# A change to a kernel

A Trainium2 kernel in raw Bass. Each change is traced through the code before it is run; then its result is given, and at the end why.

## The inputs

From the reference program:

~~~python
kernel_name = 'mk_flamingo_gated_d1_seqx_r8_d7d812'
~~~

The reference program's inputs, by name, type and shape:

~~~text
x: float32 [4, 256, 256]
ctx_2048: float32 [4, 256, 256]
g_xattn: float32 [1]
g_ffn: float32 [1]
L0_xattn_Wq: float32 [256, 256]
L0_xattn_bq: float32 [256]
L0_xattn_Wkv: float32 [256, 512]
L0_xattn_bkv: float32 [512]
L0_xattn_Wp: float32 [256, 256]
L0_xattn_bp: float32 [256]
L0_ffn_lut: float32 [16]
L0_ffn_gate_idx: int32 [688, 256]
L0_ffn_up_idx: int32 [688, 256]
L0_ffn_down_idx: int32 [256, 688]
~~~

## The kernel

This version passes the check below.

~~~python
import concourse.bass as bass
from concourse import mybir
from contextlib import ExitStack
import math
def gated_cross_attention_and_lut_ffn(
    nc: bass.Bass,
    x: bass.AP,
    ctxT: bass.AP,
    g_xattn: bass.AP,
    g_ffn: bass.AP,
    Wq: bass.AP,
    bq: bass.AP,
    Wkv: bass.AP,
    bkv: bass.AP,
    bvT: bass.AP,
    Wp: bass.AP,
    bp: bass.AP,
    lut: bass.AP,
    idx: bass.AP,
    group: bass.AP,
    out: bass.AP,
):
    fp32, fp16, bf16 = mybir.dt.float32, mybir.dt.float16, mybir.dt.bfloat16
    u8, u16, i32, u32 = mybir.dt.uint8, mybir.dt.uint16, mybir.dt.int32, mybir.dt.uint32
    ALU = mybir.AluOpType
    ACT = mybir.ActivationFunctionType
    AX = mybir.AxisListType
    P = 128
    C = x.shape[1]
    TOK = x.shape[0]
    KEYS = ctxT.shape[1]
    H = 16
    D = C // H
    CC = C // P
    NT = TOK // P
    KT_ = KEYS // P
    PAIRS = H // 2
    HALF = 512
    PACK = 4
    BLK = KEYS // (P * PACK)
    MATS = idx.shape[0]
    IR = 16
    VG = P // IR
    F = idx.shape[1] * idx.shape[2] // C
    FCH = -(-F // P)
    FR = F - (FCH - 1) * P
    FB = 2
    FG = FCH // FB
    LUT = lut.shape[0] * lut.shape[1]
    VP = LUT // VG
    IC = F * C // IR
    GS = F // IR
    PG = 6
    JG = 8
    PIECES = [(m, a, min(PG, GS - a), P) for m in range(2) for a in range(0, GS, PG)] + \
             [(2, (f, j), JG, P if f < FCH - 1 else FR) for f in range(FCH) for j in range(0, C // IR, JG)]
    NP = len(PIECES)
    HOTS = 2
    NB = 4
    ROUND = 1.5 * 2.0 ** 23
    QMAX, PMAX, SMIN = 127.0, 255.0, 1e-8
    EPS = 1e-5
    LAG = 3
    with ExitStack() as ctx:
        def sb(name, shape, dt):
            return ctx.enter_context(nc.sbuf_tensor(name, shape, dt))
        def pb(name, shape, dt):
            return ctx.enter_context(nc.psum_tensor(name, shape, dt))
        def sem(name):
            return ctx.enter_context(nc.semaphore(name))
        x_sb = sb("x_sb", [P, NT, C], fp32)
        ctxT_sb = sb("ctxT_sb", [P, CC, KEYS], fp32)
        wq_sb = sb("wq_sb", [P, CC, C], fp32)
        wkv_sb = sb("wkv_sb", [P, CC, 2 * C], fp32)
        wp_sb = sb("wp_sb", [P, CC, C], fp32)
        bq_sb = sb("bq_sb", [P, C], fp32)
        bk_sb = sb("bk_sb", [P, C], fp32)
        bp_sb = sb("bp_sb", [P, C], fp32)
        bv_sb = sb("bv_sb", [P, CC], fp32)
        gates = sb("gates", [P, 2], fp32)
        entry = sb("entry", [P, VP], fp32)
        group_sb = sb("group_sb", [P, VP], fp32)
        idx_sb = sb("idx_sb", [P, F * C // P], i32)
        idx16 = sb("idx16", [P, F * C // P], bf16)
        spread = [sb(f"spread{i}", [P, IC], bf16) for i in range(2)]
        ident = sb("ident", [P, P], fp32)
        ident16 = sb("ident16", [P, P], fp16)
        identb = sb("identb", [P, P], bf16)
        tg = sb("tg", [P, 2], fp32)
        tg2h = sb("tg2h", [P, 1], fp32)
        xn = sb("xn", [P, NT, C], fp32)
        stats1 = sb("stats1", [P, NT, 6], fp32)
        mv1 = sb("mv1", [P, NT, 2], fp32)
        std1 = sb("std1", [P, NT], fp32)
        rstd1 = sb("rstd1", [P, NT], fp32)
        shift1 = sb("shift1", [P, NT], fp32)
        keysT = sb("keysT", [P, PAIRS, KEYS], fp16)
        vT = sb("vT", [P, CC, KEYS], fp32)
        vTint = sb("vTint", [P, CC, KEYS], bf16)
        vint = sb("vint", [P, BLK * PACK, C], bf16)
        vmax = sb("vmax", [P, CC], fp32)
        vscale = sb("vscale", [P, CC], fp32)
        vinv = sb("vinv", [P, CC], fp32)
        wg = sb("wg", [P, CC, FCH * P], fp32)
        wu = sb("wu", [P, CC, FCH * P], fp32)
        wd = sb("wd", [P, FCH, C], fp32)
        hot = [[sb(f"hot{i}{v}", [P, PG * C], bf16) for v in range(VP)] for i in range(HOTS)]
        same_row = sb("same_row", [P, IR], fp32)
        entry_hi = sb("entry_hi", [P, VP, 3], bf16)
        entry_rest = sb("entry_rest", [P, VP, 2], fp32)
        pickers = sb("pickers", [P, VP, 3, IR], bf16)
        z = sb("z", [P, 2 * C], fp32)
        zmax = sb("zmax", [P, 2 * H], fp32)
        zscale = sb("zscale", [P, 2 * H], fp32)
        zinv = sb("zinv", [P, 2 * H], fp32)
        zdiv = sb("zdiv", [P, 2 * C], fp32)
        zq = sb("zq", [P, 2 * C], fp32)
        kparts = [sb(f"kparts{i}", [P, 2 * H, 4, D], fp16) for i in range(2)]
        qparts = sb("qparts", [P, H, 4, D], fp16)
        xnT = sb("xnT", [P, NT, C], fp32)
        queriesT = [sb(f"queriesT{i}", [P, H, P], fp16) for i in range(2)]
        psum_of_exp = [sb(f"psum_of_exp{i}", [P, H], fp32) for i in range(2)]
        rsum = sb("rsum", [P, H], fp32)
        onorm = sb("onorm", [P, C], fp32)
        oT = sb("oT", [P, CC, P], fp32)
        x1 = [sb(f"x1_{i}", [P, C], fp32) for i in range(2)]
        stats2 = sb("stats2", [P, 6], fp32)
        mv2 = sb("mv2", [P, 2], fp32)
        vare = sb("vare", [P, 1], fp32)
        half_bits = sb("half_bits", [P, 1], i32)
        rs = [sb(f"rs{i}", [P, 1], fp32) for i in range(2)]
        nt1 = sb("nt1", [P, 1], fp32)
        nt2 = sb("nt2", [P, 1], fp32)
        yn = sb("yn", [P, C], fp32)
        yT = sb("yT", [P, CC, P], fp32)
        th = sb("th", [P, FB * P], fp32)
        hT = sb("hT", [P, FCH * P], fp32)
        negmax = [sb(f"negmax{i}", [P, 1], fp32) for i in range(2)]
        ebias = [sb(f"ebias{i}", [P, 1], fp32) for i in range(2)]
        p8 = [sb(f"p8_{i}", [P, KEYS], u8) for i in range(2)]
        p8T = [sb(f"p8T{i}", [P, BLK * P], u32) for i in range(NB)]
        probsT = [sb(f"probsT{i}", [P, BLK, P, PACK], bf16) for i in range(NB)]
        S = [pb(f"S{i}", [P, KEYS], fp32) for i in range(2)]
        PT = pb("PT", [P, HALF], fp32)
        O = pb("O", [P, HALF], fp32)
        W = [pb(f"W{i}", [P, HALF], fp32) for i in range(2)]
        names = """in_wk in_wv in_x in_wq in_small in_entry in_wp
            consts zero_rows gates_ready bp_scaled xbias_ready
            stats_ready std_ready rstd_ready xn_step xn_ready xnT_ready xnT_stored
            kproj_ready k_step khi_ready klo_ready kparts_ready kT_ready kT_stored
            vproj_ready vT_ready v_step vint_ready vtr_ready vint_stored
            idx16_ready entry_step pickers_ready hot_ready weights_ready weights_stored cleared
            qproj_ready q_step quant_step qparts_ready qT_ready qT_stored
            scores_ready max_ready bias_ready probs_ready pT_ready pT_stored probsT_ready pv_ready
            o_step onorm_ready oT_stored attn_ready x1_ready ln_step yn_ready yT_stored
            gate_up_ready tanh_ready silu_step h_ready down_ready res_ready stored0 stored1""".split()
        s = {n: sem(n) for n in names}
        in_ctx = [sem(f"in_ctx{c}") for c in range(2)]
        in_idx = [sem(f"in_idx{m}") for m in range(MATS)]
        kept = [sem(f"kept{m}") for m in range(MATS)]
        in_spread = [sem(f"in_spread{m}") for m in range(MATS)]
        idx_dram = nc.dram_tensor("idx_dram", [MATS, IR, IC], bf16, kind="Internal").ap()
        block = ctx.enter_context(nc.Block())
        QP, QBIAS, QMAX_AT, QSCALE, QUANT, QT_ = 2, 3, 4, 5, 4, 8
        ON, OT, PROJ, X1, YT = 3, 4, 5, 6, 15
        GU = {0: 0, 1: 1, 3: 2, 4: 3, 7: 4, 9: 5}
        TANH = {1: 0, 4: 1, 9: 2}
        SILU = {2: 0, 5: 1, 10: 2}
        DOWN = {11: (0, 1), 12: (2, 3), 13: (4, 5)}
        RES = 14
        NORM = {(7, 1): 0, (14, 1): 14}
        NORM.update({(8 + i // 2, i % 2): 1 + i for i in range(13)})
        LN = 14
        DVE_COPIES = (0, 8, 10, 12)
        def hot_piece(u):
            return u + HOTS if u + HOTS < NP else None
        def lut_piece(u):
            return u + 1 if u + 1 < NP else None
        def bcast(a, n):
            return a.rearrange("(o n) -> o n", o=1).broadcast_to([P, n])
        @block.sync
        def _(sp):
            for c in range(2):
                keys = slice(c * HALF, (c + 1) * HALF)
                sp.dma_start(ctxT_sb[:, :, keys], ctxT.rearrange("(k p) n -> p k n", p=P)[:, :, keys]).then_inc(in_ctx[c], 16)
                if c == 0:
                    sp.dma_start(x_sb[:, :, :], x.rearrange("(t p) c -> p t c", p=P)).then_inc(s["in_x"], 16)
            sp.dma_start(idx_sb[:, :], idx[0, :, :]).then_inc(in_idx[0], 16)
            sp.dma_start(group_sb[:, :], group).then_inc(s["in_entry"], 16)
            for g in range(VG):
                sp.dma_start(entry[g * IR:(g + 1) * IR, :],
                             lut[g:g + 1, :].broadcast_to([IR, VP])).then_inc(s["in_entry"], 16)
            for m in range(MATS):
                sp.wait_ge(s["idx16_ready"], m + 1)
                if m + 1 < MATS:
                    sp.dma_start(idx_sb[:, :], idx[m + 1, :, :]).then_inc(in_idx[m + 1], 16)
                sp.dma_start(idx_dram[m, :, :].rearrange("a b -> (a b)").rearrange("(p n) -> p n", p=P),
                             idx16[:, :]).then_inc(kept[m], 16)
                sp.wait_ge(kept[m], 16)
                if m >= 2:
                    sp.wait_ge(s["hot_ready"], len([q for q in PIECES if q[0] <= m - 2]))
                for v in range(VG):
                    sp.dma_start(spread[m % 2][v * IR:(v + 1) * IR, :], idx_dram[m, :, :]).then_inc(in_spread[m], 16)
            for t in range(NT):
                sp.wait_ge(s["res_ready"], t + 1)
                sp.dma_start(out[t * P:(t + 1) * P, :], x1[t % 2][:, :]).then_inc(s[f"stored{t % 2}"], 16)
            for i in range(2):
                sp.wait_ge(s[f"stored{i}"], 16 * (NT // 2))
        @block.gpsimd
        def _(pool):
            for m in (ident, ident16, identb):
                pool.memset(m[:, :], 1.0).then_inc(s["consts"], 1)
            pool.wait_ge(s["consts"], 3)
            for m in (ident, ident16, identb):
                pool.affine_select(out=m[:, :], in_=m[:, :], compare_op=ALU.is_equal, fill=0.0, base=0,
                                   pattern=[[-1, P]], channel_multiplier=1).then_inc(s["consts"], 1)
            for q in queriesT:
                pool.memset(q[:, :, :], 0.0).then_inc(s["zero_rows"], 1)
            def indices_to_16_bits(m):
                pool.wait_ge(in_idx[m], 16)
                if m:
                    pool.wait_ge(kept[m - 1], 16)
                pool.tensor_scalar(idx16[:, :], idx_sb[:, :], 1.0, 0.0, ALU.mult, ALU.add).then_inc(s["idx16_ready"], 1)
            def repeat_lower_part(b):
                pool.wait_ge(s["klo_ready"], b + 1)
                pool.tensor_scalar(kparts[b % 2][:, :, 3, :], kparts[b % 2][:, :, 1, :], 1.0, 0.0, ALU.mult, ALU.add).then_inc(s["kparts_ready"], 1)
            indices_to_16_bits(0)
            repeat_lower_part(0)
            indices_to_16_bits(1)
            repeat_lower_part(1)
            indices_to_16_bits(2)
            repeat_lower_part(2)
            repeat_lower_part(3)
            pool.memset(wd[:, FCH - 1, :], 0.0).then_inc(s["cleared"], 1)
            pool.memset(wg[:, :, F:], 0.0).then_inc(s["cleared"], 1)
            pool.memset(wu[:, :, F:], 0.0).then_inc(s["cleared"], 1)
            def quantise_q(n, step):
                heads = lambda a: a[:, 0:C].rearrange("p (h d) -> p h d", h=H)
                wide = lambda a: a[:, 0:H].unsqueeze(2).broadcast_to([P, H, D])
                k = 6 * n
                if step == 0:
                    pool.wait_ge(s["q_step"], 4 * n + 4)
                    pool.tensor_tensor(heads(zdiv), heads(z), wide(zinv), ALU.mult).then_inc(s["quant_step"], 1)
                    pool.wait_ge(s["quant_step"], k + 1)
                    pool.tensor_scalar(zdiv[:, 0:C], zdiv[:, 0:C], 1.0, ROUND, ALU.mult, ALU.add).then_inc(s["quant_step"], 1)
                if step == 1:
                    pool.wait_ge(s["quant_step"], k + 2)
                    pool.tensor_scalar(zdiv[:, 0:C], zdiv[:, 0:C], -ROUND, 1.0, ALU.add, ALU.mult).then_inc(s["quant_step"], 1)
                    pool.wait_ge(s["quant_step"], k + 3)
                    pool.tensor_tensor(heads(zq), heads(zdiv), wide(zscale), ALU.mult).then_inc(s["quant_step"], 1)
                if step == 2:
                    pool.wait_ge(s["quant_step"], k + 4)
                    if n:
                        pool.wait_ge(s["qT_ready"], n)
                    pool.tensor_scalar(qparts[:, :, 0:2, :], heads(zq).unsqueeze(2).broadcast_to([P, H, 2, D]),
                                       1.0, 0.0, ALU.mult, ALU.add).then_inc(s["quant_step"], 1)
                    pool.wait_ge(s["quant_step"], k + 5)
                    pool.tensor_tensor(qparts[:, :, 2, :], heads(zq), qparts[:, :, 0, :], ALU.subtract).then_inc(s["quant_step"], 1)
                    pool.wait_ge(s["quant_step"], k + 6)
                    pool.tensor_scalar(qparts[:, :, 3, :], qparts[:, :, 2, :], 1.0, 0.0, ALU.mult, ALU.add).then_inc(s["qparts_ready"], 1)
            def beside(t, h):
                if t == 0 and h < NT:
                    pool.tensor_tensor(x_sb[:, h, :], x_sb[:, h, :], bp_sb[:, :], ALU.add).then_inc(s["xbias_ready"], 1)
                if t + 1 < NT and QUANT <= h < QUANT + 3:
                    quantise_q(t + 1, h - QUANT)
            for k in range(3):
                quantise_q(0, k)
            pool.wait_ge(s["gates_ready"], 1)
            pool.tensor_scalar(bp_sb[:, :], bp_sb[:, :], tg[:, 0:1], 0.0, ALU.mult, ALU.add).then_inc(s["bp_scaled"], 1)
            pool.wait_ge(s["bp_scaled"], 1)
            pool.wait_ge(s["xn_ready"], NT)
            for u in range(NT * H):
                pool.wait_ge(s["pT_stored"], u + 1)
                if u >= NB:
                    pool.wait_ge(s["pv_ready"], u - NB + 1)
                pool.tensor_scalar(probsT[u % NB][:, :, :, :].rearrange("p a b c -> p (a b c)"),
                                   p8T[u % NB][:, :].bitcast(u8), 1.0, 0.0, ALU.mult, ALU.add).then_inc(s["probsT_ready"], 1)
                beside(*divmod(u, H))
        @block.scalar
        def _(act):
            act.dma_start(wkv_sb[:, :, 0:C], Wkv.rearrange("(k p) n -> p k n", p=P)[:, :, 0:C]).then_inc(s["in_wk"], 16)
            act.dma_start(wkv_sb[:, :, C:2 * C], Wkv.rearrange("(k p) n -> p k n", p=P)[:, :, C:2 * C]).then_inc(s["in_wv"], 16)
            act.dma_start(bk_sb[:, :], bcast(bkv[0:C], C)).then_inc(s["in_small"], 16)
            act.dma_start(bv_sb[:, :], bvT).then_inc(s["in_small"], 16)
            act.dma_start(bq_sb[:, :], bcast(bq, C)).then_inc(s["in_small"], 16)
            act.dma_start(bp_sb[:, :], bcast(bp, C)).then_inc(s["in_small"], 16)
            act.dma_start(gates[:, 0:1], bcast(g_xattn, 1)).then_inc(s["in_small"], 16)
            act.dma_start(gates[:, 1:2], bcast(g_ffn, 1)).then_inc(s["in_small"], 16)
            act.dma_start(wq_sb[:, :, :], Wq.rearrange("(k p) n -> p k n", p=P)).then_inc(s["in_wq"], 16)
            act.dma_start(wp_sb[:, :, :], Wp.rearrange("(k p) n -> p k n", p=P)).then_inc(s["in_wp"], 16)
            def first_part(b):
                act.wait_ge(s["k_step"], 7 * (b + 1))
                if b >= 2:
                    act.wait_ge(s["kT_ready"], 2 * (b - 1))
                nc.scalar.copy(kparts[b % 2][:, :, 0:4:2, :],
                               zq[:, :].rearrange("p (h d) -> p h d", d=D).unsqueeze(2).broadcast_to([P, 2 * H, 2, D])).then_inc(s["khi_ready"], 1)
            def store_kT(j):
                act.wait_ge(s["kT_ready"], j + 1)
                source = (PT, O)[j % 2][:, :]
                nc.scalar.copy(keysT[:, :, j * P:(j + 1) * P].bitcast(fp32),
                               source.rearrange("p (a b) -> p a b", a=PAIRS)).then_inc(s["kT_stored"], 1)
            def store_vT(m):
                act.wait_ge(s["vproj_ready"], m + 1)
                nc.scalar.activation(vT[:, m, :], S[m][:, :], ACT.Identity, bias=bv_sb[:, m:m + 1]).then_inc(s["vT_ready"], 1)
            def norm_x(tiles):
                for t in tiles:
                    nc.scalar.activation(xn[:, t, :], x_sb[:, t, :], ACT.Identity, scale=rstd1[:, t:t + 1],
                                         bias=shift1[:, t:t + 1]).then_inc(s["xn_ready"], 1)
            def store_xnT(i):
                act.wait_ge(s["xnT_ready"], i + 1)
                nc.scalar.copy(xnT[:, i * NT // 2:(i + 1) * NT // 2, :].rearrange("p a b -> p (a b)"), S[i][:, :]).then_inc(s["xnT_stored"], 1)
            act.wait_ge(s["stats_ready"], 1)
            nc.scalar.activation(std1[:, :], mv1[:, :, 1], ACT.Sqrt).then_inc(s["std_ready"], 1)
            act.wait_ge(s["in_small"], 16 * 6)
            nc.scalar.activation(tg[:, :], gates[:, :], ACT.Tanh).then_inc(s["gates_ready"], 1)
            first_part(0)
            act.wait_ge(s["rstd_ready"], 2)
            store_vT(0)
            norm_x(range(0, NT // 2))
            first_part(1)
            store_vT(1)
            norm_x(range(NT // 2, NT))
            store_kT(0)
            store_kT(1)
            first_part(2)
            store_kT(2)
            store_kT(3)
            store_xnT(0)
            store_xnT(1)
            first_part(3)
            for j in range(4, KT_):
                store_kT(j)
            def store_qT(n):
                act.wait_ge(s["qT_ready"], n + 1)
                act.wait_ge(s["zero_rows"], 2)
                if n >= 2:
                    act.wait_ge(s["scores_ready"], (n - 1) * H)
                q = queriesT[n % 2]
                for e in range(2):
                    rows = slice(64 * e, 64 * e + 64)
                    nc.scalar.copy(q[rows, :, :].rearrange("p (a e) b -> p a e b", e=2)[:, :, e, :].bitcast(fp32),
                                   W[1][rows, :].rearrange("p (a b) -> p a b", a=PAIRS)).then_inc(s["qT_stored"], 1)
            def exp_unit(u, t, h):
                act.wait_ge(s["bias_ready"], u + 1)
                if u >= 2:
                    act.wait_ge(s["pT_ready"], u - 1)
                nc.scalar.activation(p8[u % 2][:, :], S[u % 2][:, :], ACT.Exp, bias=ebias[u % 2][:, :],
                                     accum_out=psum_of_exp[t % 2][:, h:h + 1]).then_inc(s["probs_ready"], 1)
            def store_pT(u):
                if u >= 2 * H and u % H in DVE_COPIES:
                    return
                act.wait_ge(s["pT_ready"], u + 1)
                if u >= NB:
                    act.wait_ge(s["probsT_ready"], u - NB + 1)
                nc.scalar.copy(p8T[u % NB][:, :].bitcast(u16), PT[:, 0:BLK * P].bitcast(u16)).then_inc(s["pT_stored"], 1)
            def store_weights(i):
                act.wait_ge(s["weights_ready"], i + 1)
                if i == 0:
                    act.wait_ge(s["cleared"], 3)
                m, at, n, rows = PIECES[i]
                piece = W[0][0:rows, :]
                if m < 2:
                    target = (wg, wu)[m][:, :, at * IR:(at + n) * IR]
                    piece = piece[:, 0:CC * n * IR].rearrange("p (k o) -> p k o", k=CC)
                else:
                    f, j = at
                    piece, target = piece[:, 0:n * IR], wd[0:rows, f, j * IR:(j + n) * IR]
                nc.scalar.copy(target, piece).then_inc(s["weights_stored"], 1)
            def transposed(p, h):
                return (p + 1) * H + h if p + 1 < NT else NT * H + (1 if h == OT else 2)
            def store_oT(p):
                act.wait_ge(s["pT_ready"], transposed(p, OT))
                for m in range(CC):
                    nc.scalar.mul(oT[:, m, :], PT[:, C + m * P:C + (m + 1) * P], vscale[:, m:m + 1]).then_inc(s["oT_stored"], 1)
            def store_yT(p):
                act.wait_ge(s["pT_ready"], transposed(p, YT))
                nc.scalar.copy(yT[:, :, :].rearrange("p a b -> p (a b)"), PT[:, C:2 * C]).then_inc(s["yT_stored"], 1)
            def tanh_gate(p, g):
                n = FG * p + g
                act.wait_ge(s["gate_up_ready"], n + 1)
                if n:
                    act.wait_ge(s["h_ready"], n)
                nc.scalar.activation(th[:, :], W[0][:, 0:FB * P], ACT.Tanh, scale=0.5).then_inc(s["tanh_ready"], 1)
            def beside(t, h):
                if t < NT and lut_piece(t * H + h) is not None:
                    store_weights(lut_piece(t * H + h))
                if t + 1 < NT and h == QT_:
                    store_qT(t + 1)
                if 1 <= t <= NT:
                    if h == OT:
                        store_oT(t - 1)
                    if h == YT:
                        store_yT(t - 1)
                if t >= 2 and h in TANH:
                    tanh_gate(t - 2, TANH[h])
            for m in range(CC):
                act.wait_ge(s["vtr_ready"], m + 1)
                nc.scalar.copy(vint[:, :, m * P:(m + 1) * P].bitcast(fp32),
                               S[m][:, 0:HALF].rearrange("p (a b) -> p a b", a=BLK * PACK)).then_inc(s["vint_stored"], 1)
            store_qT(0)
            store_weights(0)
            for t in range(NT):
                for h in range(H):
                    u = t * H + h
                    exp_unit(u, t, h)
                    if u:
                        store_pT(u - 1)
                    beside(t, h)
            store_pT(NT * H - 1)
            for t in (NT, NT + 1):
                for h in range(H):
                    beside(t, h)
        @block.vector
        def _(dve):
            def chain(ins, sm, n):
                ins.then_inc(s[sm], 1)
                dve.wait_ge(s[sm], n)
            def heads(a):
                return a.rearrange("p (h d) -> p h d", d=D)
            def second_part(b):
                dve.wait_ge(s["khi_ready"], b + 1)
                nc.vector.tensor_tensor(kparts[b % 2][:, :, 1, :], heads(zq[:, :]), kparts[b % 2][:, :, 0, :],
                                        ALU.subtract).then_inc(s["klo_ready"], 1)
            dve.wait_ge(s["in_x"], 16)
            for t in range(NT):
                nc.vector.bn_stats(stats1[:, t, :], x_sb[:, t, :]).then_inc(s["xn_step"], 1)
            for t in range(NT):
                dve.wait_ge(s["xn_step"], t + 1)
                nc.vector.bn_aggr(mv1[:, t, :], stats1[:, t, :]).then_inc(s["xn_step"], 1)
            dve.wait_ge(s["xn_step"], 2 * NT)
            nc.vector.tensor_scalar(mv1[:, :, 1], mv1[:, :, 1], EPS, None, ALU.add).then_inc(s["stats_ready"], 1)
            def invert_std():
                dve.wait_ge(s["std_ready"], 1)
                nc.vector.reciprocal(rstd1[:, :], std1[:, :]).then_inc(s["rstd_ready"], 1)
            def shift_x():
                dve.wait_ge(s["rstd_ready"], 1)
                nc.vector.scalar_tensor_tensor(shift1[:, :], mv1[:, :, 0], -1.0, rstd1[:, :], ALU.mult, ALU.mult).then_inc(s["rstd_ready"], 1)
            def scale_bq():
                nc.vector.tensor_scalar(bq_sb[:, :], bq_sb[:, :], D ** -0.5, None, ALU.mult).then_inc(s["xn_step"], 1)
            def halve_gate():
                dve.wait_ge(s["gates_ready"], 1)
                nc.vector.tensor_scalar(tg2h[:, :], tg[:, 1:2], 0.5, None, ALU.mult).then_inc(s["xn_step"], 1)
            def entry_step(k):
                if k == 0:
                    dve.wait_ge(s["consts"], 6)
                    ins = nc.vector.tensor_reduce(same_row[:, :], ident[:, :].rearrange("p (v r) -> p r v", r=IR), AX.X, ALU.add)
                else:
                    dve.wait_ge(s["entry_step"], k)
                if k == 1:
                    dve.wait_ge(s["in_entry"], 16 * (VG + 1))
                    ins = nc.vector.tensor_copy(entry_hi[:, :, 0], entry[:, :])
                if k == 2:
                    ins = nc.vector.tensor_tensor(entry_rest[:, :, 0], entry[:, :], entry_hi[:, :, 0], ALU.subtract)
                if k == 3:
                    ins = nc.vector.tensor_copy(entry_hi[:, :, 1], entry_rest[:, :, 0])
                if k == 4:
                    ins = nc.vector.tensor_tensor(entry_rest[:, :, 1], entry_rest[:, :, 0], entry_hi[:, :, 1], ALU.subtract)
                if k == 5:
                    ins = nc.vector.tensor_copy(entry_hi[:, :, 2], entry_rest[:, :, 1])
                if k == 6:
                    ins = nc.vector.tensor_tensor(pickers[:, :, :, :].rearrange("p v e r -> p (v e) r"),
                                                  same_row[:, :].unsqueeze(1).broadcast_to([P, VP * 3, IR]),
                                                  entry_hi[:, :, :].rearrange("p v e -> p (v e)").unsqueeze(2).broadcast_to([P, VP * 3, IR]),
                                                  ALU.mult)
                ins.then_inc(s["pickers_ready" if k == 6 else "entry_step"], 1)
            def largest_v(m):
                dve.wait_ge(s["vT_ready"], m + 1)
                nc.vector.tensor_reduce(vmax[:, m:m + 1], vT[:, m, :], AX.X, ALU.max, apply_absolute_value=True).then_inc(s["v_step"], 1)
            def scale_v():
                dve.wait_ge(s["v_step"], 2)
                nc.vector.tensor_scalar(vscale[:, :], vmax[:, :], 1.0 / QMAX, SMIN, ALU.mult, ALU.max).then_inc(s["v_step"], 1)
            def invert_v():
                dve.wait_ge(s["v_step"], 3)
                nc.vector.reciprocal(vinv[:, :], vscale[:, :]).then_inc(s["v_step"], 1)
            def round_v(m):
                dve.wait_ge(s["v_step"], 4)
                nc.vector.tensor_scalar(vT[:, m, :], vT[:, m, :], vinv[:, m:m + 1], ROUND, ALU.mult, ALU.add).then_inc(s["v_step"], 1)
            def integers_of_v(m):
                dve.wait_ge(s["v_step"], 5 + m)
                nc.vector.tensor_scalar(vTint[:, m, :], vT[:, m, :], ROUND, None, ALU.subtract).then_inc(s["vint_ready"], 1)
            fill = {
                (0, 1): invert_std, (0, 2): shift_x, (0, 4): scale_bq, (0, 5): halve_gate,
                (1, 1): lambda: entry_step(0), (1, 2): lambda: entry_step(1), (1, 4): lambda: entry_step(2),
                (1, 5): lambda: entry_step(3), (1, 6): lambda: entry_step(4),
                (2, 1): lambda: entry_step(5), (2, 2): lambda: entry_step(6), (2, 4): lambda: largest_v(0),
                (3, 1): lambda: largest_v(1), (3, 2): scale_v, (3, 4): invert_v, (3, 5): lambda: round_v(0),
                (3, 6): lambda: integers_of_v(0),
            }
            dve.wait_ge(s["in_small"], 16 * 6)
            for b in range(KT_ // 2):
                n = 7 * b
                def k_step(ins, k):
                    ins.then_inc(s["k_step"], 1)
                    if (b, k) in fill:
                        fill[b, k]()
                    dve.wait_ge(s["k_step"], n + k)
                wide = lambda a: a[:, :].unsqueeze(2).broadcast_to([P, 2 * H, D])
                dve.wait_ge(s["kproj_ready"], b + 1)
                k_step(nc.vector.tensor_tensor(z[:, :].rearrange("p (j c) -> p j c", j=2),
                                               W[b % 2][:, :].rearrange("p (j c) -> p j c", j=2),
                                               bk_sb[:, :].unsqueeze(1).broadcast_to([P, 2, C]), ALU.add), 1)
                k_step(nc.vector.tensor_reduce(zmax[:, :], heads(z[:, :]), AX.X, ALU.max, apply_absolute_value=True), 2)
                nc.vector.tensor_scalar(zscale[:, :], zmax[:, :], 1.0 / QMAX, SMIN, ALU.mult, ALU.max).then_inc(s["k_step"], 1)
                if b:
                    second_part(b - 1)
                dve.wait_ge(s["k_step"], n + 3)
                k_step(nc.vector.reciprocal(zinv[:, :], zscale[:, :]), 4)
                k_step(nc.vector.tensor_tensor(heads(zdiv[:, :]), heads(z[:, :]), wide(zinv), ALU.mult), 5)
                k_step(nc.vector.tensor_scalar(zdiv[:, :], zdiv[:, :], ROUND, ROUND, ALU.add, ALU.subtract), 6)
                nc.vector.tensor_tensor(heads(zq[:, :]), heads(zdiv[:, :]), wide(zscale), ALU.mult).then_inc(s["k_step"], 1)
            def query_step(n, k):
                if k == 0:
                    dve.wait_ge(s["qproj_ready"], n + 1)
                    if n:
                        dve.wait_ge(s["quant_step"], 6 * (n - 1) + 6)
                    nc.vector.scalar_tensor_tensor(z[:, 0:C], W[1][:, 0:C], D ** -0.5, bq_sb[:, :], ALU.mult, ALU.add).then_inc(s["q_step"], 1)
                else:
                    dve.wait_ge(s["q_step"], 4 * n + k)
                if k == 1:
                    nc.vector.tensor_reduce(zmax[:, 0:H], heads(z[:, 0:C]), AX.X, ALU.max, apply_absolute_value=True).then_inc(s["q_step"], 1)
                if k == 2:
                    nc.vector.tensor_scalar(zscale[:, 0:H], zmax[:, 0:H], 1.0 / QMAX, SMIN, ALU.mult, ALU.max).then_inc(s["q_step"], 1)
                if k == 3:
                    nc.vector.reciprocal(zinv[:, 0:H], zscale[:, 0:H]).then_inc(s["q_step"], 1)
            dve.wait_ge(s["xn_step"], 2 * NT + 2)
            query_step(0, 0)
            round_v(1)
            second_part(KT_ // 2 - 1)
            query_step(0, 1)
            integers_of_v(1)
            query_step(0, 2)
            query_step(0, 3)
            def mark_places(i):
                m, at, n, rows = PIECES[i]
                if i == 0 or PIECES[i - 1][0] != m:
                    dve.wait_ge(in_spread[m], 16 * VG)
                if i >= HOTS:
                    dve.wait_ge(s["weights_ready"], i - HOTS + 1)
                indices = spread[m % 2]
                for v in range(VP):
                    target = hot[i % HOTS][v]
                    if m < 2:
                        target, source = target[:, 0:n * C], indices[:, at * C:(at + n) * C]
                    else:
                        f, j = at
                        target = target[:, 0:n * rows].rearrange("p (j f) -> p j f", j=n)
                        source = indices[:, :].rearrange("p (j f) -> p j f", f=F)[:, j:j + n, f * P:f * P + rows]
                    last = nc.vector.tensor_scalar(target, source, group_sb[:, v:v + 1], None, ALU.is_equal)
                last.then_inc(s["hot_ready"], 1)
            def max_unit(u, between):
                dve.wait_ge(s["scores_ready"], u + 1)
                nc.vector.tensor_reduce(negmax[u % 2][:, :], S[u % 2][:, :], AX.X, ALU.max, negate=True).then_inc(s["max_ready"], 1)
                between()
                dve.wait_ge(s["max_ready"], u + 1)
                if u >= 2:
                    dve.wait_ge(s["probs_ready"], u - 1)
                nc.vector.tensor_scalar(ebias[u % 2][:, :], negmax[u % 2][:, :], math.log(PMAX), None, ALU.add).then_inc(s["bias_ready"], 1)
            def copy_pT(u):
                dve.wait_ge(s["pT_ready"], u + 1)
                if u >= NB:
                    dve.wait_ge(s["probsT_ready"], u - NB + 1)
                nc.vector.tensor_copy(p8T[u % NB][:, :], PT[:, 0:BLK * P].bitcast(u32)).then_inc(s["pT_stored"], 1)
            def invert_sums(p):
                dve.wait_ge(s["probs_ready"], H * (p + 1))
                nc.vector.reciprocal(rsum[:, :], psum_of_exp[p % 2][:, :]).then_inc(s["o_step"], 1)
            def normalise_o(p):
                dve.wait_ge(s["o_step"], p + 1)
                dve.wait_ge(s["pv_ready"], H * (p + 1))
                if p:
                    dve.wait_ge(s["oT_stored"], 2 * p)
                nc.vector.tensor_tensor(heads(onorm[:, :]), heads(O[:, 0:C]),
                                        rsum[:, :].unsqueeze(2).broadcast_to([P, H, D]), ALU.mult).then_inc(s["onorm_ready"], 1)
            def residual(p):
                dve.wait_ge(s["attn_ready"], p + 1)
                if p == 0:
                    dve.wait_ge(s["xbias_ready"], NT)
                if p >= 2:
                    dve.wait_ge(s[f"stored{p % 2}"], 16 * (p // 2))
                nc.vector.scalar_tensor_tensor(x1[p % 2][:, :], W[1][:, 0:C], tg[:, 0:1], x_sb[:, p, :], ALU.mult, ALU.add).then_inc(s["x1_ready"], 1)
            def norm_step(p, k):
                if k:
                    dve.wait_ge(s["ln_step"], LN * p + k)
                a, b = rs[(k - 5) // 3 % 2], rs[((k - 5) // 3 + 1) % 2]
                if k == 0:
                    dve.wait_ge(s["x1_ready"], p + 1)
                    ins = nc.vector.bn_stats(stats2[:, :], x1[p % 2][:, :])
                elif k == 1:
                    ins = nc.vector.bn_aggr(mv2[:, :], stats2[:, :])
                elif k == 2:
                    ins = nc.vector.tensor_scalar(vare[:, :], mv2[:, 1:2], EPS, None, ALU.add)
                elif k == 3:
                    ins = nc.vector.tensor_scalar(half_bits[:, :], vare[:, :].bitcast(i32), 1, None, ALU.logical_shift_right)
                elif k == 4:
                    ins = nc.vector.tensor_scalar(rs[0][:, :].bitcast(i32), half_bits[:, :], -1.0, float(0x5F3759DF), ALU.mult, ALU.add)
                elif k == LN:
                    if p:
                        dve.wait_ge(s["yT_stored"], p)
                    nc.vector.tensor_scalar(yn[:, :], x1[p % 2][:, :], mv2[:, 0:1], rs[1][:, :],
                                            ALU.subtract, ALU.mult).then_inc(s["yn_ready"], 1)
                    return
                elif k % 3 == 2:
                    ins = nc.vector.scalar_tensor_tensor(nt1[:, :], a[:, :], vare[:, :], a[:, :], ALU.mult, ALU.mult)
                elif k % 3 == 0:
                    ins = nc.vector.tensor_scalar(nt2[:, :], nt1[:, :], -0.5, 1.5, ALU.mult, ALU.add)
                else:
                    ins = nc.vector.tensor_tensor(b[:, :], a[:, :], nt2[:, :], ALU.mult)
                ins.then_inc(s["ln_step"], 1)
            def silu(p, g):
                n = FG * p + g
                cols = slice(g * FB * P, (g + 1) * FB * P)
                dve.wait_ge(s["tanh_ready"], n + 1)
                nc.vector.scalar_tensor_tensor(th[:, :], th[:, :], 1.0, W[0][:, 0:FB * P], ALU.add, ALU.mult).then_inc(s["silu_step"], 1)
                dve.wait_ge(s["silu_step"], n + 1)
                if p:
                    dve.wait_ge(s["down_ready"], p)
                nc.vector.tensor_tensor(hT[:, cols], th[:, :], W[0][:, FB * P:2 * FB * P], ALU.mult).then_inc(s["h_ready"], 1)
            def result(p):
                dve.wait_ge(s["down_ready"], p + 1)
                nc.vector.scalar_tensor_tensor(x1[p % 2][:, :], W[1][:, 0:C], tg2h[:, :], x1[p % 2][:, :], ALU.mult, ALU.add).then_inc(s["res_ready"], 1)
            def between(t, h):
                if t + 1 < NT and h == QSCALE:
                    query_step(t + 1, 2)
                if 1 <= t <= NT:
                    if h == ON:
                        invert_sums(t - 1)
                    if (h, 0) in NORM:
                        norm_step(t - 1, NORM[h, 0])
            def beside(t, h):
                if 1 <= t <= NT:
                    if h == ON:
                        normalise_o(t - 1)
                    if h == X1:
                        residual(t - 1)
                    if (h, 1) in NORM:
                        norm_step(t - 1, NORM[h, 1])
                if t + 1 < NT:
                    if h == QBIAS:
                        query_step(t + 1, 0)
                    if h == QMAX_AT:
                        query_step(t + 1, 1)
                    if h == QSCALE:
                        query_step(t + 1, 3)
                if t >= 2:
                    if h in SILU:
                        silu(t - 2, SILU[h])
                    if h == RES:
                        result(t - 2)
            for i in range(HOTS):
                mark_places(i)
            for t in range(NT):
                for h in range(H):
                    u = t * H + h
                    max_unit(u, lambda: between(t, h))
                    if u > 2 * H and (u - 1) % H in DVE_COPIES:
                        copy_pT(u - 1)
                    beside(t, h)
                    if hot_piece(u) is not None:
                        mark_places(hot_piece(u))
            for t in (NT, NT + 1):
                for h in range(H):
                    between(t, h)
                    beside(t, h)
        @block.tensor
        def _(pe):
            pe.wait_ge(in_ctx[0], 16)
            pe.wait_ge(s["in_wk"], 16)
            def project_k(b):
                if b >= 2:
                    pe.wait_ge(s["k_step"], 7 * (b - 2) + 1)
                for j in range(2):
                    for k in range(CC):
                        last = nc.tensor.matmul(W[b % 2][:, j * C:(j + 1) * C], ctxT_sb[:, k, (2 * b + j) * P:(2 * b + j + 1) * P],
                                                wkv_sb[:, k, 0:C], start=(k == 0), stop=(k == CC - 1))
                last.then_inc(s["kproj_ready"], 1)
            def project_v(m):
                for c in range(KEYS // HALF):
                    for k in range(CC):
                        last = nc.tensor.matmul(S[m][:, c * HALF:(c + 1) * HALF],
                                                wkv_sb[:, k, C + m * P:C + (m + 1) * P],
                                                ctxT_sb[:, k, c * HALF:(c + 1) * HALF],
                                                start=(k == 0), stop=(k == CC - 1))
                last.then_inc(s["vproj_ready"], 1)
            def transpose_k(b):
                pe.wait_ge(s["kparts_ready"], b + 1)
                for j in (2 * b, 2 * b + 1):
                    if j >= 2:
                        pe.wait_ge(s["kT_stored"], j - 1)
                    bank = (PT, O)[j % 2][:, :].bitcast(fp16)
                    for a in range(PAIRS):
                        h = (j % 2) * H + 2 * a
                        source = kparts[b % 2][:, h:h + 2, :, :].rearrange("p h e d -> p (h e d)")
                        last = nc.tensor.transpose(bank[:, a * P:(a + 1) * P],
                                                   source, ident16[:, :])
                    last.then_inc(s["kT_ready"], 1)
            def transpose_q(n):
                pe.wait_ge(s["qparts_ready"], n + 1)
                if n >= 2:
                    pe.wait_ge(s["x1_ready"], n - 1)
                for a in range(PAIRS):
                    source = qparts[:, 2 * a:2 * a + 2, :, :].rearrange("p h e d -> p (h e d)")
                    last = nc.tensor.transpose(W[1][:, :].bitcast(fp16)[:, a * P:(a + 1) * P],
                                               source, ident16[:, :])
                last.then_inc(s["qT_ready"], 1)
            def project_q(n):
                if n == 0:
                    pe.wait_ge(s["xnT_stored"], 2)
                    pe.wait_ge(s["in_wq"], 16)
                    pe.wait_ge(s["k_step"], 7 * (KT_ // 2 - 1) + 1)
                else:
                    pe.wait_ge(s["qT_stored"], 2 * n)
                if n >= 4:
                    pe.wait_ge(s["res_ready"], n - 3)
                for k in range(CC):
                    last = nc.tensor.matmul(W[1][:, 0:C], xnT[:, n, k * P:(k + 1) * P], wq_sb[:, k, :], start=(k == 0), stop=(k == CC - 1))
                last.then_inc(s["qproj_ready"], 1)
            def transpose_xn(i):
                pe.wait_ge(s["vT_ready"], i + 1)
                pe.wait_ge(s["xn_ready"], (i + 1) * NT // 2)
                for t in range(NT // 2):
                    for k in range(CC):
                        last = nc.tensor.transpose(S[i][:, t * C + k * P:t * C + (k + 1) * P],
                                                   xn[:, i * NT // 2 + t, k * P:(k + 1) * P], ident[:, :])
                last.then_inc(s["xnT_ready"], 1)
            project_k(0)
            project_k(1)
            pe.wait_ge(in_ctx[1], 16)
            pe.wait_ge(s["in_wv"], 16)
            project_v(0)
            project_k(2)
            project_v(1)
            pe.wait_ge(s["consts"], 6)
            project_k(3)
            transpose_k(0)
            transpose_k(1)
            transpose_xn(0)
            transpose_xn(1)
            project_q(0)
            transpose_k(2)
            transpose_k(3)
            for m in range(CC):
                pe.wait_ge(s["vint_ready"], m + 1)
                for i in range(BLK * PACK):
                    first = i // PACK * P * PACK + i % PACK
                    last = nc.tensor.transpose(S[m][:, 0:HALF].bitcast(bf16)[:, i * P:(i + 1) * P],
                                               vTint[:, m, first:first + P * PACK - PACK + 1:PACK], identb[:, :])
                last.then_inc(s["vtr_ready"], 1)
            transpose_q(0)
            pe.wait_ge(s["pickers_ready"], 1)
            def scores(u, t, h):
                if u >= 2:
                    pe.wait_ge(s["probs_ready"], u - 1)
                if h == 0:
                    pe.wait_ge(s["qT_stored"], 2 * (t + 1))
                if u < 2:
                    pe.wait_ge(s["vint_stored"], CC)
                    pe.wait_ge(s["kT_stored"], KT_)
                for c in range(KEYS // HALF):
                    last = nc.tensor.matmul(S[u % 2][:, c * HALF:(c + 1) * HALF], queriesT[t % 2][:, h, :],
                                            keysT[:, h // 2, c * HALF:(c + 1) * HALF], start=True, stop=True)
                last.then_inc(s["scores_ready"], 1)
            def transpose_p(u, rows=None):
                pe.wait_ge(s["probs_ready"], u + 1)
                if u:
                    pe.wait_ge(s["pT_stored"], u)
                if u % H == OT and u >= H:
                    pe.wait_ge(s["oT_stored"], 2 * (u // H))
                if u % H == YT and u >= H:
                    pe.wait_ge(s["yT_stored"], u // H)
                for b in range(BLK):
                    last = nc.tensor.transpose(PT[:, b * P:(b + 1) * P],
                                               p8[u % 2][:, b * P * PACK:(b + 1) * P * PACK].bitcast(fp32), ident[:, :])
                if rows is not None:
                    for k in range(CC):
                        last = nc.tensor.transpose(PT[:, C + k * P:C + (k + 1) * P], rows[:, k * P:(k + 1) * P], ident[:, :])
                last.then_inc(s["pT_ready"], 1)
            def times_v(u):
                t, h = divmod(u, H)
                pe.wait_ge(s["probsT_ready"], u + 1)
                if h == 0 and t:
                    pe.wait_ge(s["onorm_ready"], t)
                for i in range(BLK * PACK):
                    last = nc.tensor.matmul(O[:, h * D:(h + 1) * D], probsT[u % NB][:, i // PACK, :, i % PACK],
                                            vint[:, i, h * D:(h + 1) * D], start=(i == 0), stop=(i == BLK * PACK - 1))
                last.then_inc(s["pv_ready"], 1)
            def decode_weights(i):
                m, at, n, rows = PIECES[i]
                pe.wait_ge(s["hot_ready"], i + 1)
                if i:
                    pe.wait_ge(s["weights_stored"], i)
                if m < 2:
                    chunks = [((g * C + k * P), (k * n + g)) for g in range(n) for k in range(CC)]
                else:
                    chunks = [(j * rows, j) for j in range(n)]
                for first, to in chunks:
                    col = to * IR
                    for v in range(VP):
                        for e in range(3):
                            last = nc.tensor.matmul(W[0][0:rows, col:col + IR], hot[i % HOTS][v][:, first:first + rows],
                                                    pickers[:, v, e, :], start=(v == e == 0), stop=(v == VP - 1 and e == 2))
                last.then_inc(s["weights_ready"], 1)
            def transposed_beside(t, h):
                if 1 <= t <= NT and h == OT:
                    pe.wait_ge(s["onorm_ready"], t)
                    return onorm
                if 1 <= t <= NT and h == YT:
                    pe.wait_ge(s["yn_ready"], t)
                    return yn
            def project_o(p):
                pe.wait_ge(s["oT_stored"], 2 * (p + 1))
                if p == 0:
                    pe.wait_ge(s["in_wp"], 16)
                pe.wait_ge(s["q_step"], 4 * min(p + 2, NT - 1) + 1)
                if p >= 2:
                    pe.wait_ge(s["res_ready"], p - 1)
                for k in range(CC):
                    last = nc.tensor.matmul(W[1][:, 0:C], oT[:, k, :], wp_sb[:, k, :], start=(k == 0), stop=(k == CC - 1))
                last.then_inc(s["attn_ready"], 1)
            def gate_up(p, c):
                g, j = divmod(c, FB)
                if c == 0:
                    pe.wait_ge(s["yT_stored"], p + 1)
                    if p == 0:
                        pe.wait_ge(s["weights_stored"], NP)
                if j == 0 and p + g:
                    pe.wait_ge(s["h_ready"], FG * p + g)
                for w, half in ((wg, 0), (wu, FB * P)):
                    for k in range(CC):
                        last = nc.tensor.matmul(W[0][:, half + j * P:half + (j + 1) * P], w[:, k, c * P:(c + 1) * P], yT[:, k, :],
                                                start=(k == 0), stop=(k == CC - 1))
                if j == FB - 1:
                    last.then_inc(s["gate_up_ready"], 1)
            def down(p, cs):
                for c in cs:
                    if c == 0:
                        pe.wait_ge(s["qT_stored"], 2 * min(p + 4, NT))
                        pe.wait_ge(s["x1_ready"], min(p + 2, NT))
                    if c % FB == 0:
                        pe.wait_ge(s["h_ready"], FG * p + c // FB + 1)
                    last = nc.tensor.matmul(W[1][:, 0:C], hT[:, c * P:(c + 1) * P], wd[:, c, :], start=(c == 0), stop=(c == FCH - 1))
                if FCH - 1 in cs:
                    last.then_inc(s["down_ready"], 1)
            def beside(t, h):
                if t + 1 < NT:
                    if h == QP:
                        project_q(t + 1)
                    if h == QT_:
                        transpose_q(t + 1)
                if 1 <= t <= NT:
                    if h == PROJ:
                        project_o(t - 1)
                if t < NT and lut_piece(t * H + h) is not None:
                    decode_weights(lut_piece(t * H + h))
                if t >= 2 and h in GU:
                    gate_up(t - 2, GU[h])
                if t >= 2 and h in DOWN:
                    down(t - 2, DOWN[h])
            decode_weights(0)
            scores(0, 0, 0)
            for t in range(NT):
                for h in range(H):
                    u = t * H + h
                    if u + 1 < NT * H:
                        scores(u + 1, *divmod(u + 1, H))
                    if u:
                        transpose_p(u - 1, transposed_beside(t, h))
                    if u >= LAG:
                        times_v(u - LAG)
                    beside(t, h)
            transpose_p(NT * H - 1)
            for u in range(NT * H - LAG, NT * H):
                times_v(u)
            for t in (NT, NT + 1):
                for h in range(H):
                    rows = transposed_beside(t, h)
                    if rows is not None:
                        pe.wait_ge(s["pT_stored"], NT * H)
                        if h == YT:
                            pe.wait_ge(s["oT_stored"], 2 * NT)
                        for k in range(CC):
                            last = nc.tensor.transpose(PT[:, C + k * P:C + (k + 1) * P], rows[:, k * P:(k + 1) * P], ident[:, :])
                        last.then_inc(s["pT_ready"], 1)
                    beside(t, h)
def kernel(**inputs):
    import numpy as np
    import concourse.bacc as bacc
    from concourse.bass_utils import run_bass_kernel_spmd
    a = {n: np.ascontiguousarray(v) for n, v in inputs.items()}
    c = a["x"].shape[-1]
    rows_of_16 = lambda i: i.reshape(-1, 16, i.shape[1]).transpose(1, 0, 2).reshape(128, -1)
    arrays = {
        "x": a["x"].reshape(-1, c),
        "ctxT": np.ascontiguousarray(a["ctx_2048"].reshape(-1, c).T),
        "g_xattn": a["g_xattn"],
        "g_ffn": a["g_ffn"],
        "Wq": a["L0_xattn_Wq"],
        "bq": a["L0_xattn_bq"],
        "Wkv": a["L0_xattn_Wkv"],
        "bkv": a["L0_xattn_bkv"],
        "bvT": np.ascontiguousarray(a["L0_xattn_bkv"][c:].reshape(-1, 128).T),
        "Wp": a["L0_xattn_Wp"],
        "bp": a["L0_xattn_bp"],
        "lut": np.ascontiguousarray(a["L0_ffn_lut"].reshape(-1, 8).T),
        "idx": np.stack([rows_of_16(a["L0_ffn_gate_idx"]), rows_of_16(a["L0_ffn_up_idx"]),
                         rows_of_16(a["L0_ffn_down_idx"])]),
        "group": np.stack([np.arange(128) // 16, np.arange(128) // 16 + 8], axis=1).astype(np.float32),
    }
    nc = bacc.Bacc("TRN2", target_bir_lowering=False, num_devices=1)
    args = [nc.dram_tensor(n, v.shape, mybir.dt.from_np(v.dtype), kind="ExternalInput").ap() for n, v in arrays.items()]
    args.append(nc.dram_tensor("out", arrays["x"].shape, mybir.dt.float32, kind="ExternalOutput").ap())
    gated_cross_attention_and_lut_ffn(nc, *args)
    r = run_bass_kernel_spmd(nc, [arrays], core_ids=[0])
    return r.results[0]["out"].reshape(a["x"].shape)
~~~

## The check

Each version is built for the chip and then run in the instruction-level simulator with its race detector on. The run must end, and the outputs must be finite and agree with the reference within bounds. A version can fail by a data race, a semaphore race, a deadlock, NaN or inf, wrong values, a read of memory that it has not written, or a refusal by the build. The simulator fills memory that was never written with NaN and refuses most reads of bytes that still belong to an earlier tile. The race detector takes semaphore waits and drains, with what follows from them, as order. Queue order serves between TensorE's matmuls and transposes, except in the row-tile case below; on another engine it does not order a compute instruction's write after an earlier compute instruction's read, whatever the distance. It also counts as data races, when nothing orders them, two engines on one PSUM bank and 32-partition quadrant, reads included; two matmuls from different row tiles of one tiling mode into one bank and quadrant; and two Pool instructions in which different Q7 cores both read or both write the same 16 partitions, the cores being counted from each operand's start partition. A wait on an engine's compute instruction covers its earlier compute instructions. Most reads of SBUF or PSUM bytes last written under another tensor's name are refused, padding included.

## Change 1, to the kernel above

~~~diff
--- before.py
+++ after.py
@@ -136,6 +136,7 @@
         th = sb("th", [P, FB * P], fp32)
         hT = sb("hT", [P, FCH * P], fp32)
         negmax = [sb(f"negmax{i}", [P, 1], fp32) for i in range(2)]
+        unused = vTint[:, 0, :]
         ebias = [sb(f"ebias{i}", [P, 1], fp32) for i in range(2)]
         p8 = [sb(f"p8_{i}", [P, KEYS], u8) for i in range(2)]
         p8T = [sb(f"p8T{i}", [P, BLK * P], u32) for i in range(NB)]
@@ -344,7 +345,7 @@
                 act.wait_ge(s["bias_ready"], u + 1)
                 if u >= 2:
                     act.wait_ge(s["pT_ready"], u - 1)
-                nc.scalar.activation(p8[u % 2][:, :], S[u % 2][:, :], ACT.Exp, bias=ebias[u % 2][:, :],
+                nc.scalar.activation(p8[u % 2][:, :], S[u % 2][:, :], ACT.Exp, bias=ebias[u % 2][:, :], scale=-1.0,
                                      accum_out=psum_of_exp[t % 2][:, h:h + 1]).then_inc(s["probs_ready"], 1)
             def store_pT(u):
                 if u >= 2 * H and u % H in DVE_COPIES:
@@ -436,7 +437,7 @@
                 dve.wait_ge(s["rstd_ready"], 1)
                 nc.vector.scalar_tensor_tensor(shift1[:, :], mv1[:, :, 0], -1.0, rstd1[:, :], ALU.mult, ALU.mult).then_inc(s["rstd_ready"], 1)
             def scale_bq():
-                nc.vector.tensor_scalar(bq_sb[:, :], bq_sb[:, :], D ** -0.5, None, ALU.mult).then_inc(s["xn_step"], 1)
+                nc.vector.tensor_scalar(bq_sb[:, :], bq_sb[:, :], -D ** -0.5, None, ALU.mult).then_inc(s["xn_step"], 1)
             def halve_gate():
                 dve.wait_ge(s["gates_ready"], 1)
                 nc.vector.tensor_scalar(tg2h[:, :], tg[:, 1:2], 0.5, None, ALU.mult).then_inc(s["xn_step"], 1)
@@ -513,7 +514,7 @@
                     dve.wait_ge(s["qproj_ready"], n + 1)
                     if n:
                         dve.wait_ge(s["quant_step"], 6 * (n - 1) + 6)
-                    nc.vector.scalar_tensor_tensor(z[:, 0:C], W[1][:, 0:C], D ** -0.5, bq_sb[:, :], ALU.mult, ALU.add).then_inc(s["q_step"], 1)
+                    nc.vector.scalar_tensor_tensor(z[:, 0:C], W[1][:, 0:C], -D ** -0.5, bq_sb[:, :], ALU.mult, ALU.add).then_inc(s["q_step"], 1)
                 else:
                     dve.wait_ge(s["q_step"], 4 * n + k)
                 if k == 1:
@@ -549,12 +550,9 @@
                 last.then_inc(s["hot_ready"], 1)
             def max_unit(u, between):
                 dve.wait_ge(s["scores_ready"], u + 1)
-                nc.vector.tensor_reduce(negmax[u % 2][:, :], S[u % 2][:, :], AX.X, ALU.max, negate=True).then_inc(s["max_ready"], 1)
+                nc.vector.tensor_scalar(unused, S[u % 2][:, :], math.log(PMAX), None, ALU.add, ALU.min,
+                                        accum_out=ebias[u % 2][:, :]).then_inc(s["bias_ready"], 1)
                 between()
-                dve.wait_ge(s["max_ready"], u + 1)
-                if u >= 2:
-                    dve.wait_ge(s["probs_ready"], u - 1)
-                nc.vector.tensor_scalar(ebias[u % 2][:, :], negmax[u % 2][:, :], math.log(PMAX), None, ALU.add).then_inc(s["bias_ready"], 1)
             def copy_pT(u):
                 dve.wait_ge(s["pT_ready"], u + 1)
                 if u >= NB:
~~~

### Trace

1. The diff, in order.
- `unused = vTint[:, 0, :]`: a bf16 view [128, 1024] of an existing SBUF tensor.
- `exp_unit`: `scale=-1.0` on the Exp that reads S[u % 2] and ebias[u % 2].
- `scale_bq`: the factor becomes `-D ** -0.5`, on bq_sb.
- `query_step` k == 0: the factor on W[1][:, 0:C] becomes `-D ** -0.5`.
- `max_unit`: the reduce into negmax, its `max_ready` increment and wait, the `probs_ready` wait and the bias add all go. One `tensor_scalar` writes `unused` and accumulates into ebias[u % 2], then increments bias_ready.

2. Signs. Python reads `-D ** -0.5` as -(16 ** -0.5) = -0.25. With z' = -0.25·W + (-0.25·bq), z' is exactly -z. zmax uses `apply_absolute_value=True`, so zscale and zinv do not change. Adding ROUND = 1.5·2^23 rounds ties to even, which is symmetric in sign, and the fp16 parts negate exactly. So queriesT, and with it S, is negated: S' = -S. bq_sb has no other reader, and the K path uses bk_sb, so nothing else flips.

3. Bias value. Exp needs log 255 - max S. The new instruction forms S' + log 255 and accumulates with min: log 255 + min S' = log 255 - max S. Exp computes exp(-1·S' + bias) = exp(S - max S + log 255), at most 255, as u8 p8 needs. Does the bf16 output round the minimum? ebias is fp32, and the Trainium skill's VectorE page gives fp32 compute and describes the accumulator output as its own read instruction after the main one. The bf16 rounding stays in `unused`. Values agree.

4. Legality. The input is S[u % 2][:, :], fp32 PSUM over two banks, as in the removed reduce. There is one PSUM tensor input. The outputs are SBUF: [128, 1024] bf16, and [128, 1] fp32. Shapes match. scalar2 is None, with op1 = min serving as the accumulator's operation. The printed lines have no other use of that form on this engine, so a little doubt stays about the builder. `unused` adds no space, and vTint is created before the alias. `negmax` remains allocated and is never touched.

5. Is vTint still being read at the first overwrite? PE transposes vTint[:, m, ...] and increments vtr_ready; ACT copies and increments vint_stored. scores(0) has `pe.wait_ge(s["vint_stored"], CC)` = 2, and max_unit(0) waits scores_ready 1. All vTint readers are done. integers_of_v(0) wrote vTint before vint_ready 1, which PE awaited, so that earlier write is complete too. Nobody reads vTint afterwards.

6. Does ebias lose its guard now that `probs_ready >= u - 1` is gone? At u = 2 the overwritten slot 0 was read by exp 0. max_unit(2) waits scores_ready 3, from scores(2), which waited probs_ready 1, i.e. exp 0 complete. At u = 9, scores_ready 10 comes from scores(9) after probs_ready 8, i.e. exp 7. At the last unit U the same chain gives exp U - 2. For u = 0 and 1 there is no earlier reader. The removed wait was implied by the scores chain.

7. S banks. exp u waits bias_ready u + 1, now raised by the instruction that itself reads S[u % 2], so ACT and DVE do not meet in those banks. PE rewrites that slot in scores(u + 2), after probs_ready u + 1, hence after exp u and so after the DVE read. Count: one bias_ready increment per unit, always by DVE, as before. max_ready has no remaining waiter or incrementer, so no engine hangs on it.

8. Two DVE writes to `unused`. Unit 1 waits scores_ready 2; scores(1) has no probs_ready wait, so no semaphore orders unit 0's output before unit 1's. Is that a race? Both are writes by one in-order engine, with no read of `unused` between. The check names a write after an earlier read as what queue order fails to order; it does not name write after write. The skill page says a DVE instruction follows the drain of the previous one, and warns that this does not save a read after write. There is no such read here. The final content is irrelevant. This remains the riskiest access.

9. The removed max_ready wait also fenced every earlier DVE instruction. Which DVE overwrites relied on it?
- rsum: invert_sums(1) at t = 2, h = 3 waits probs_ready 32. exp 31 waited pT_ready 30, from a PE transpose queued after PE's wait on onorm_ready 1 at t = 1, h = 4. normalise_o(0) is done.
- mv2, vare, rs[1]: norm_step(1, 0) follows attn_ready 2 in residual(1); PE's project_o(1) lies after its wait for yn_ready 1 at h = 15. The yn read is done. Inside one norm every k from 1 on waits ln_step 14p + k, covering nt1, nt2, rs and half_bits.
- zmax, zscale, zinv: steps wait q_step 4n + k; k == 0 waits quant_step 6n, and Pool had waited q_step 4n.
- x1: residual(2) waits stored0 16. result(0) overwrites x1 after down_ready 1, behind yn_ready 1.
- th, hT, hot: the waits on tanh_ready, silu_step, down_ready and weights_ready are in place.
Each keeps its own fence.

10. bias_ready is now raised before `between()` rather than after. Did ACT rely on it covering `between`? psum_of_exp[0] is read by invert_sums(0) at u = 19 and rewritten by exp 32, which waits bias_ready 33. That is issued after u = 19's between, so it covers it. For query_step(t + 1, 2), Pool waits q_step itself. Closed.

11. Weighing. Values match algebraically, the ebias slot is closed by scores(u) waiting `probs_ready` u - 1, and vTint by `vint_stored`. The riskiest new access is the repeated write of `unused`, closed by DVE's in-order writes with no reader between; a smaller doubt is the accumulator form at the build. The forecast is that the version passes.

Verdict before the run: it passes the check (chance of passing: 79 in 100).

### Result

The version failed with a data race.

~~~text
RaceCondition: Single-core race (core 0)
WRITE(vTint) without proper synchronization with prior op WRITE(vTint) which is DVE instruction #77, but this WRITE is only synchronized with DVE instructions through #74.
Prior Instruction I-1766 : DVE TensorScalarPtr wait:S[scores_ready]>=1 out=[dt.bfloat16@vTint_set:[[2048, 128], [1, 1024]], dt.float32@ebias0_set:[[1, 128], [1, 1]]] in=[dt.float32@S0_set:[[1024, 128], [1, 1024]], 5.541263545158426] op0=AluOpType.add reverse0=False op1=AluOpType.min reverse1=False apply_transpose=False is_tensor_scalar_addr=False is_scalar_tensor_tensor=False is_tensor_tensor_scan=False negate_second_output=False  update:S[bias_ready]++1
Current Instruction I-1771 : DVE TensorScalarPtr wait:S[scores_ready]>=2 out=[dt.bfloat16@vTint_set:[[2048, 128], [1, 1024]], dt.float32@ebias1_set:[[1, 128], [1, 1]]] in=[dt.float32@S1_set:[[1024, 128], [1, 1024]], 5.541263545158426] op0=AluOpType.add reverse0=False op1=AluOpType.min reverse1=False apply_transpose=False is_tensor_scalar_addr=False is_scalar_tensor_tensor=False is_tensor_tensor_scan=False negate_second_output=False  update:S[bias_ready]++1
~~~

## Trying a fix

Step 8 names this pair but wrongly clears it. Both lines are the new `tensor_scalar` in `max_unit`: I-1766, unit 0 (`scores_ready` >= 1), is DVE instruction #77; I-1771, unit 1 (`scores_ready` >= 2), is synchronized only through #74. Both write the same row of `vTint`. `scores(1)` waits for nothing that unit 0 increments, so `scores_ready` 2 says nothing of #77's completion. The change set this off by routing every unit's output into the single `unused` view while deleting the `max_ready` wait for u + 1. A repair can be a wait on unit u's completion before unit u + 1 writes. `bias_ready` u + 1 supplies it. After `between()`, where the deleted wait stood, it also restores that wait's cover over earlier DVE instructions; a wait at the head of `max_unit` would come later, after `beside`.

~~~diff
--- before.py
+++ after.py
@@ -554,4 +554,5 @@
                                         accum_out=ebias[u % 2][:, :]).then_inc(s["bias_ready"], 1)
                 between()
+                dve.wait_ge(s["bias_ready"], u + 1)
             def copy_pT(u):
                 dve.wait_ge(s["pT_ready"], u + 1)
~~~

Unit u alone raises `bias_ready` to u + 1, and its instruction is issued before the wait, so the wait cannot deadlock. It orders every write of `unused` after the previous one, and each later increment after the counted ones. No space is added. What remains is the accumulator form, whose minimum the first run never compared with the reference, and some access hidden behind the first race. Both weigh less than the closed fence, so a pass is likely. Chance of passing: 86 in 100.

The patched version passed the check.

The run confirms that the race is gone, that the build takes the accumulator form and that the values agree; the patched version was not run on a chip. The added wait is real order, so it cures the fault. It gives up letting `beside(t, h)` start before the unit's scan of S completes. With the fence back, the run does not test step 9's claim. The unused `negmax` and `max_ready` could be removed.

## Why change 1 failed

The deciding rule is the check's, confirmed by the message: semaphore waits and drains, with what follows from them, order, and among compute instructions queue order serves only between TensorE's, except in the row-tile case. Two VectorE writes to the same bytes therefore need such an order between them even when nobody reads them. The passing kernel had no such scratch write, and its `max_ready` wait fenced DVE against itself in every unit.

On a chip the code shows no harm from this pair: after `vint_stored` reaches CC nothing reads `vTint`, so whichever write lands last is irrelevant. Not run on a chip.

The trace in hindsight. Step 8 is false where it closes this pair, and step 11 rests on it. It wrote that "no semaphore orders unit 0's output before unit 1's", then closed the pair with "it does not name write after write". A rule's silence was taken as permission.

Step 8 also leaned on the VectorE page's drain. That page adds that a next op that is not held starts earlier, and calls the drain a start-to-start gap and not a data-visibility fence, so step 8 could not rest the order of the two writes on it.

"The final content is irrelevant" bears on harm to results, not on the detector. Step 6 had already shown that `scores_ready` u + 1 proves only exp u - 2, which leaves unit u - 1 unordered by that chain.

Step 4's doubt about the accumulator form did not come true: the build accepted it, and the patched version's values agreed with the reference.

To carry over. When a change gives repeated instructions of an engine other than TensorE a throwaway output, check that a semaphore wait or an explicit drain, directly or through a chain of waits, separates each write from the previous write to the same bytes, even if nobody reads them, above all when the change also removes a same-engine wait.
